# A change to a kernel

A Trainium2 kernel in Tile for eight cores. Each change is traced through the code before it is run; then its result is given, and at the end why.

## The inputs

From the reference program:

~~~python
kernel_name = 'mk_seq_preln_d1_jaxref_r8_fae5c9'
_drawn_inputs = setup_float32
def setup_float32(seed: int=0):
    np.random.seed(seed)
    _w = jnp.asarray
    def _L0_attn_setup():
        import math
        import jax, jax.numpy as jnp
        import numpy as np
        B, T, D = (2, 256, 256)
        H = 16
        HD = D // H
        key = jax.random.key(0)
        k1, k2, k3 = jax.random.split(key, 3)
        x = jax.random.normal(k1, (B, T, D), dtype=jnp.float32)
        w_attn = jax.random.normal(k2, (D, 3 * D), dtype=jnp.float32) * (1.0 / math.sqrt(D))
        w_proj = jax.random.normal(k3, (D, D), dtype=jnp.float32) * (1.0 / math.sqrt(D))
        return {'x': x, 'w_attn': w_attn, 'w_proj': w_proj}
    _L0_attn_in = _L0_attn_setup()
    def _L0_ffn_setup():
        import jax, jax.numpy as jnp
        import numpy as np
        from jax import lax
        H = 256
        I = 128
        E = 32
        K = 4
        SH_I = 256
        EPS = 1e-06
        def _rmsnorm(x, w, eps=EPS):
            var = jnp.mean(jnp.square(x.astype(jnp.float32)), axis=-1, keepdims=True)
            return (x * lax.rsqrt(var + eps)).astype(x.dtype) * w
        key = jax.random.key(0)
        ks = jax.random.split(key, 8)
        s = lambda d: 1.0 / np.sqrt(d)
        return {'x': jax.random.normal(ks[0], (2, 256, H), jnp.float32), 'norm_w': jnp.ones((H,), jnp.float32), 'router_w': jax.random.normal(ks[1], (E, H), jnp.float32) * s(H), 'w1': jax.random.normal(ks[2], (E, H, 2 * I), jnp.float32) * s(H), 'w2': jax.random.normal(ks[3], (E, I, H), jnp.float32) * s(I), 'sg': jax.random.normal(ks[4], (H, SH_I), jnp.float32) * s(H), 'su': jax.random.normal(ks[5], (H, SH_I), jnp.float32) * s(H), 'sd': jax.random.normal(ks[6], (SH_I, H), jnp.float32) * s(SH_I)}
    _L0_ffn_in = _L0_ffn_setup()
    _d = {'L0_attn_x': _L0_attn_in['x'], 'L0_attn_w_attn': _L0_attn_in['w_attn'], 'L0_attn_w_proj': _L0_attn_in['w_proj'], 'L0_ffn_norm_w': _L0_ffn_in['norm_w'], 'L0_ffn_router_w': _L0_ffn_in['router_w'], 'L0_ffn_w1': _L0_ffn_in['w1'], 'L0_ffn_w2': _L0_ffn_in['w2'], 'L0_ffn_sg': _L0_ffn_in['sg'], 'L0_ffn_su': _L0_ffn_in['su'], 'L0_ffn_sd': _L0_ffn_in['sd']}
    _x0 = _d['L0_attn_x']
    _d['L0_attn_x'] = jax.random.normal(jax.random.fold_in(jax.random.key(0), 1), (1, 1024, 256), dtype=_x0.dtype)
    del _x0
    return _d
def setup_float32(seed=0):
    import zlib
    import numpy as np
    out = dict(_drawn_inputs(seed))
    spreads = {'L0_ffn_norm_w': (1.0, 0.2)}
    factors = {}
    for name, (base, spread) in spreads.items():
        noise = np.random.default_rng([zlib.crc32(name.encode()), seed]).standard_normal(out[name].shape)
        drawn = base * np.exp(spread * noise) if base else spread * noise
        out[name] = jnp.asarray(drawn.astype(out[name].dtype))
    for name, factor in factors.items():
        out[name] = (out[name] * factor).astype(out[name].dtype)
    return out
def setup_inputs():
    return {k: jnp.asarray(v).astype(jnp.bfloat16) for k, v in setup_float32(0).items()}
~~~

## The kernel

This version passes the check below.

~~~python
from concourse import mybir
import concourse.bass as bass
ACT = mybir.ActivationFunctionType
ALU = mybir.AluOpType
BF = mybir.dt.bfloat16
F32 = mybir.dt.float32
G8 = [list(range(8))]
E = 32
def input_shard_spec():
    return {"L0_attn_x": (None, ("core_a", "core_b", "hbm"), None)}
def kernel(tc, ins, outs):
    nc = tc.nc
    x, wat, wpr = ins["L0_attn_x"], ins["L0_attn_w_attn"], ins["L0_attn_w_proj"]
    out = outs[0]
    PE, DVE, POOL, SP = mybir.EngineType.PE, mybir.EngineType.DVE, mybir.EngineType.Pool, mybir.EngineType.SP
    ACTE = mybir.EngineType.Activation
    from contextlib import ExitStack
    with ExitStack() as es:
        cst = es.enter_context(tc.sbuf_pool(name="cst", bufs=1))
        wk = es.enter_context(tc.sbuf_pool(name="wk", bufs=1))
        rot = es.enter_context(tc.sbuf_pool(name="rot", bufs=3))
        pms = es.enter_context(tc.psum_pool(name="pms", bufs=1))
        pacc = es.enter_context(tc.psum_pool(name="pacc", bufs=1))
        es2 = es.enter_context(ExitStack())
        pbig = es2.enter_context(tc.psum_pool(name="pbig", bufs=2))
        es.enter_context(tc.manual_schedule(engines={PE, DVE, POOL, ACTE, SP}))
        xs = cst.tile([128, 256], BF, name="xs")
        nc.sync.dma_start(out=xs[:], in_=x[0])
        watt = cst.tile([128, 2, 768], BF, name="watt")
        nc.scalar.dma_start(out=watt[:], in_=wat[:, :].rearrange("(k p) c -> p k c", p=128))
        rws = cst.tile([E, 256], BF, name="rws")
        nc.sync.dma_start(out=rws[:], in_=ins["L0_ffn_router_w"][:, :])
        nw = cst.tile([128, 2], BF, name="nw")
        nc.sync.dma_start(out=nw[:], in_=ins["L0_ffn_norm_w"][:].rearrange("(k p) -> p k", p=128))
        wpro = cst.tile([128, 2, 256], BF, name="wpro")
        nc.sync.dma_start(out=wpro[:], in_=wpr[:, :].rearrange("(k p) c -> p k c", p=128))
        wd = []
        def wload(o, i, after=None):
            d = nc.sync.dma_start(out=o, in_=i)
            if after is None and len(wd) >= 10:
                after = wd[-4]
            if after is not None:
                tc.add_manual_dep(d.ins, after.ins.name, mybir.DependencyInfo(
                    mybir.DependencyClass.Sync, mybir.DependencyReason.DATA), reason="pace")
            wd.append(d)
        w1 = cst.tile([128, E + 2, 2, 256], BF, name="w1")
        w2 = cst.tile([128, E + 2, 256], BF, name="w2")
        sg = ins["L0_ffn_sg"][:, :].rearrange("(k p) (s c) -> p s k c", p=128, s=2)
        su = ins["L0_ffn_su"][:, :].rearrange("(k p) (s c) -> p s k c", p=128, s=2)
        for s in range(2):
            wload(w1[:, s, :, 0:128], sg[:, s])
            wload(w1[:, s, :, 128:256], su[:, s])
        w1v = ins["L0_ffn_w1"][:, :, :].rearrange("e (k p) c -> p e k c", p=128)
        w2v = ins["L0_ffn_w2"][:, :, :].rearrange("e p c -> p e c")
        wload(w1[:, 2:4], w1v[:, 0:2])
        wload(w2[:, 0:2, :], ins["L0_ffn_sd"][:, :].rearrange("(s p) c -> p s c", p=128))
        wsrc = cst.tile([128, 512], BF, name="wsrc")
        nc.vector.memset(wsrc[:], 0.0)
        wps = pacc.tile([128, 512], F32, name="wps", tag="macc")
        wpst = [wps]
        def warm_pe(n):
            for _ in range(n):
                nc.tensor.matmul(wpst[0][:, 0:256], wsrc[:, 0:128], wsrc[:, 0:256], start=True, stop=True)
        warm_pe(16)
        ident = cst.tile([128, 128], BF, name="ident")
        nc.gpsimd.memset(ident[:], 0.0)
        nc.gpsimd.affine_select(out=ident[:], in_=ident[:], pattern=[[-1, 128]], compare_op=ALU.not_equal,
                                fill=1.0, base=0, channel_multiplier=1)
        mhalf = cst.tile([128, 1], F32, name="mhalf")
        nc.gpsimd.memset(mhalf[:], -0.5)
        cmask = cst.tile([128, 128], BF, name="cmask")
        nc.gpsimd.memset(cmask[:], 3e38)
        nc.gpsimd.affine_select(out=cmask[:], in_=cmask[:], pattern=[[1, 128]], compare_op=ALU.is_ge,
                                fill=0.0, base=0, channel_multiplier=-1)
        hsel = cst.tile([128, 8], BF, name="hsel")
        nc.gpsimd.memset(hsel[:], 1.0)
        nc.gpsimd.affine_select(out=hsel[:], in_=hsel[:], pattern=[[-16, 8]], compare_op=ALU.is_ge,
                                fill=0.0, base=0, channel_multiplier=1)
        nc.gpsimd.affine_select(out=hsel[:], in_=hsel[:], pattern=[[16, 8]], compare_op=ALU.is_ge,
                                fill=0.0, base=15, channel_multiplier=-1)
        vaug = wk.tile([128, 8, 2, 17], BF, name="vaug")
        nc.vector.memset(vaug[:], 1.0)
        qka = wk.tile([64, 2, 8, 128], BF, name="qka")
        nc.vector.memset(qka[0:33, 1].bitcast(F32), 1.0019378662109375)
        nc.vector.memset(qka[0:33, 0], 0.0)
        warm = cst.tile([1, 1], F32, name="warm")
        nc.scalar.activation(warm[:], mhalf[0:1, :], ACT.Exp)
        def tile_on(sl, shape, dt, name):
            return wk.tile([128] + shape, dt, name=name)[sl]
        def ln_stats(src, sl, nm, mul=1.0, eps=1e-5):
            st = tile_on(sl, [6], F32, f"st{nm}")
            nc.vector.bn_stats(st, src)
            mv = tile_on(sl, [2], F32, f"mv{nm}")
            nc.vector.bn_aggr(mv, st)
            ve = tile_on(sl, [1], F32, f"ve{nm}")
            nc.vector.tensor_scalar(ve, mv[:, 1:2], mul, eps, ALU.mult, ALU.add)
            r = tile_on(sl, [1], F32, f"r{nm}")
            nc.gpsimd.tensor_tensor(r, ve, mhalf[sl, :], ALU.pow)
            return mv, r
        mv0, r0 = ln_stats(xs[:], slice(0, 128), "0")
        chunks = [(0, 4), (4, 8)]
        xrx = wk.tile([128, 256], BF, name="xrx")
        nrx = wk.tile([128, 8], BF, name="nrx")
        yr = [wk.tile([128, 2, 8, 16], BF, name=f"yr{ci}") for ci in range(2)]
        oc = [[wk.tile([128, 2, 256], BF, name=f"oc{ci}{h}") for h in range(2)] for ci in range(2)]
        for t in yr:
            nc.vector.memset(t[:], 0.0)
        cc = es.enter_context(tc.collective(
            replica_groups=G8, shared_outs=[qka[:], vaug[:], xrx[:], nrx[:]] + [t[:] for t in yr] + [t[:] for ts in oc for t in ts], sems=10))
        sqk, sv, sx, sy0, sy1, sf, *so = cc.sems
        sy, so = (sy0, sy1), (so[0:2], so[2:4])
        inc = cc.remote_dma_broadcast_einops(xrx[:], xs[:], remote_sem=sx, rearrange="R (S i) d -> S (R i) d",
                                             sizes=dict(S=8))
        cc.wait_inc(sx, inc, acquire=[xrx[:]])
        xn = wk.tile([128, 256], BF, name="xn")
        nc.vector.tensor_scalar(xn[:], xs[:], mv0[:, 0:1], r0[:, 0:1], ALU.subtract, ALU.mult)
        xnT = wk.tile([128, 2, 128], BF, name="xnT")
        tp = pms.tile([128, 2, 128], BF, name="tp", tag="ms")
        for k in range(2):
            nc.tensor.transpose(tp[:, k, :], xn[:, k * 128:(k + 1) * 128], ident[:])
        nc.vector.tensor_copy(xnT[:], tp[:])
        qkp = [pbig.tile([128, 2, 128], F32, name=f"qkp{g}", tag="big") for g in range(2)]
        vp = pms.tile([128, 256], F32, name="vp", tag="gb")
        for g in range(2):
            for s in range(2):
                c0 = s * 256 + g * 128
                for k in range(2):
                    nc.tensor.matmul(qkp[g][:, s, :], watt[:, k, c0:c0 + 128], xnT[:, k, :], start=k == 0, stop=k == 1)
        for k in range(2):
            nc.tensor.matmul(vp[:], xnT[:, k, :], watt[:, k, 512:768], start=k == 0, stop=k == 1)
        warm_pe(6)
        qk = [wk.tile([128, 2, 128], BF, name=f"qk{g}") for g in range(2)]
        nc.vector.tensor_copy(qk[0][:], qkp[0][:])
        nc.scalar.copy(qk[1][:], qkp[1][:])
        vs = wk.tile([128, 256], BF, name="vs")
        evac = nc.scalar.copy(vs[:], vp[:])
        wload(w1[:, 4:6], w1v[:, 2:4], after=evac)
        def w1load(b0, b1):
            for b in range(b0, b1, 2):
                wload(w1[:, 2 + b:4 + b], w1v[:, b:b + 2])
        def w2load(b0, b1):
            for b in range(b0, b1, 4):
                wload(w2[:, 2 + b:6 + b], w2v[:, b:b + 4])
        w1load(4, 16)
        w2load(0, 8)
        w1load(16, 24)
        w2load(8, 16)
        w1load(24, 32)
        w2load(16, 32)
        inc = 0
        for g in range(2):
            inc += cc.remote_dma_broadcast_einops(qka[32 * g + 1:32 * g + 17], qk[g][:], remote_sem=sqk,
                                                  rearrange="R (S p) a t -> S p a R t")
        cc.wait_inc(sqk, inc, acquire=[qka[:]])
        inc = cc.remote_dma_broadcast_einops(vaug[:, :, :, 0:16], vs[:].rearrange("t (g s d) -> t g s d", g=2, s=8),
                                             remote_sem=sv, rearrange="R t g S d -> S t R g d")
        cc.wait_inc(sv, inc, acquire=[vaug[:]])
        nps = pms.tile([128, 2, 2, 8], F32, name="nps", tag="ms")
        sq = wk.tile([128, 2, 2, 128], BF, name="sq")
        for g in range(2):
            nc.vector.tensor_tensor(sq[:, g], qk[g][:], qk[g][:], ALU.mult)
            for a in range(2):
                nc.tensor.matmul(nps[:, g, a, :], sq[:, g, a, :], hsel[:], start=True, stop=True)
        nmax = wk.tile([128, 1], BF, name="nmax")
        nc.vector.tensor_reduce(nmax[:], nps[:], mybir.AxisListType.XYZ, ALU.max)
        inc = cc.remote_dma_broadcast_einops(nrx[:].rearrange("p (r f) -> p r f", f=1), nmax[:], remote_sem=sf,
                                             repeat="R p f -> S p R f")
        cc.wait_inc(sf, inc, acquire=[nrx[:]])
        pads = [dict((nm, wk.tile([128] + sh, BF, name=f"{nm}{ci}")) for nm, sh in (
            ("yT", [2, 128]), ("xc", [256]), ("rd", [64]), ("hT", [2, 128]), ("gt", [128]), ("yT2", [2, 128])))
            for ci in range(2)]
        for p in pads:
            for t in p.values():
                nc.gpsimd.memset(t[:], 0.0)
        rwT = cst.tile([128, 2, E], BF, name="rwT")
        tpr = pms.tile([128, 2, E], BF, name="tpr", tag="ms")
        for k in range(2):
            nc.tensor.transpose(tpr[:, k, :], rws[:, k * 128:(k + 1) * 128], ident[0:E, 0:E])
        nc.vector.tensor_scalar(rwT[:], tpr[:], 0.5, None, ALU.mult)
        yps = {}
        sps, allpt, ran, exped, masked, summed = {}, {}, [], set(), set(), set()
        def scores(ci, kb):
            u = (ci, kb)
            qa, qb = chunks[ci]
            q0 = max(qa, kb)
            N = (qb - q0) * 128
            sp = sps[u] = pbig.tile([128, 2, 512], F32, name="sp", tag="big")
            for h in range(2):
                r = slice(32 * h, 32 * h + 17)
                nc.tensor.matmul(sp[:, h, 0:N], qka[r, 1, kb, :], qka[r, 0, q0:qb, :], start=True, stop=True)
            ran.append(u)
        def exps(ci, kb):
            u = (ci, kb)
            qa, qb = chunks[ci]
            N = (qb - max(qa, kb)) * 128
            if u not in allpt:
                allpt[u] = rot.tile([128, 2, 512], BF, name="pt", tag="pt", bufs=6)
            nc.scalar.activation(allpt[u][:, :, 0:N], sps[u][:, :, 0:N], ACT.Exp, scale=0.25)
            exped.add(u)
        def mask(ci, kb):
            u = (ci, kb)
            if kb >= chunks[ci][0]:
                nc.vector.tensor_tensor(allpt[u][:, :, 0:128], allpt[u][:, :, 0:128],
                                        cmask[:].unsqueeze(1).broadcast_to([128, 2, 128]), ALU.min)
            masked.add(u)
        def values(ci, kb):
            u = (ci, kb)
            qa, qb = chunks[ci]
            q0 = max(qa, kb)
            if ci not in yps:
                yps[ci] = pacc.tile([128, qb - qa, 2, 17], F32, name=f"yps{ci}", tag="yacc")
            for qt in range(q0, qb):
                for h in range(2):
                    nc.tensor.matmul(yps[ci][:, qt - qa, h, :], allpt[u][:, h, (qt - q0) * 128:(qt - q0 + 1) * 128],
                                     vaug[:, kb, h, :], start=kb == 0 and qt == qa and h == 0, stop=kb == qt,
                                     skip_group_check=True)
            summed.add(u)
        ys = {}
        def yout(ci):
            qa, qb = chunks[ci]
            nq = qb - qa
            rec = wk.tile([128, nq, 2, 1], F32, name=f"rec{ci}")
            nc.vector.reciprocal(rec[:], yps[ci][:, :, :, 16:17])
            y = ys[ci] = wk.tile([128, nq, 2, 16], BF, name=f"y{ci}")
            nc.vector.tensor_tensor(y[:], yps[ci][:, :, :, 0:16], rec[:].broadcast_to([128, nq, 2, 16]), ALU.mult)
        def ysend(ci):
            qa, qb = chunks[ci]
            y = ys[ci]
            inc = 0
            for g in range(2):
                inc += cc.remote_dma_broadcast_einops(yr[ci][16 * qa:16 * qb, g], y[:, :, g, :], remote_sem=sy[ci],
                                                      rearrange="R (S i) q d -> S (q i) R d", sizes=dict(S=8))
            cc.wait_inc(sy[ci], inc, acquire=[yr[ci][:]])
        def guard(step):
            if step == 3:
                red = gd["red"] = wk.tile([128, 1], BF, name="red")
                nc.vector.tensor_reduce(red[:], nrx[:], mybir.AxisListType.X, ALU.max)
            elif step == 4:
                rps = gd["rps"] = pms.tile([1, 128], F32, name="rps", tag="ms")
                nc.tensor.matmul(rps[:], gd["red"][:], ident[:], start=True, stop=True)
            elif step == 5:
                m1 = wk.tile([1, 1], F32, name="m1")
                nc.vector.tensor_reduce(m1[:], gd["rps"][:], mybir.AxisListType.X, ALU.max)
                fl = gd["fl"] = wk.tile([1, 1], mybir.dt.int32, name="fl")
                nc.vector.tensor_scalar(fl[:], m1[:], 280.0, None, ALU.is_gt)
            elif step == 6:
                gd["rv"] = nc.values_load(gd["fl"][:], engines=[PE, DVE, POOL, ACTE])
            else:
                gd["done"] = True
                with tc.If(gd["rv"] > 0):
                    shift()
                    for u in list(ran):
                        again(*u)
        def bank(h):
            return (pms if h == 0 else pacc).tile([128, 4, 128], F32, name=f"fb{h}", tag=("gb", "macc")[h])
        def shift():
            qmask = wk.tile([128, 128], F32, name="qmask")
            nc.gpsimd.memset(qmask[:], 3e38)
            nc.gpsimd.affine_select(out=qmask[:], in_=qmask[:], pattern=[[-1, 128]], compare_op=ALU.is_ge,
                                    fill=-1e30, base=0, channel_multiplier=1)
            mx = wk.tile([128, 2, 16], F32, name="mx")
            nc.gpsimd.memset(mx[:], -3e38)
            for h in range(2):
                r = slice(32 * h, 32 * h + 17)
                for qt in range(8):
                    for b in range(qt // 4 + 1):
                        sp = bank(b)
                        w = min(4, qt + 1 - 4 * b)
                        nc.tensor.matmul(sp[:, 0:w, :], qka[r, 0, qt, :], qka[r, 1, 4 * b:4 * b + w, :], start=True, stop=True)
                        if b == qt // 4:
                            nc.vector.tensor_tensor(sp[:, qt % 4, :], sp[:, qt % 4, :], qmask[:], ALU.min)
                        nc.vector.tensor_reduce(mx[:, b, 8 * h + qt:8 * h + qt + 1], sp[:, 0:w, :],
                                                mybir.AxisListType.XY, ALU.max)
            nc.vector.tensor_tensor(mx[:, 0], mx[:, 0], mx[:, 1], ALU.max)
            nmx = wk.tile([128, 16], BF, name="nmx")
            nc.vector.tensor_scalar(nmx[:], mx[:, 0], -1.0, None, ALU.mult)
            for h in range(2):
                for b in range(2):
                    sp = bank(b)
                    row = slice(32 * h, 32 * h + 1)
                    for t in range(4):
                        c = 8 * h + 4 * b + t
                        nc.tensor.matmul(sp[row, t, :], nmx[:, c:c + 1], ident[:], start=True, stop=True)
                    nc.vector.tensor_copy(qka[row, 0, 4 * b:4 * b + 4, :], sp[row])
        def again(ci, kb):
            u = (ci, kb)
            qa, qb = chunks[ci]
            q0 = max(qa, kb)
            n = qb - q0
            for h in range(2):
                r = slice(32 * h, 32 * h + 17)
                sp = bank(h)[:, 0:n, :] if u in exped else sps[u][:, h, 0:n * 128]
                nc.tensor.matmul(sp, qka[r, 1, kb, :], qka[r, 0, q0:qb, :], start=True, stop=True)
                if u in exped:
                    nc.scalar.activation(allpt[u][:, h, 0:n * 128], sp, ACT.Exp, scale=0.25)
            if u in masked:
                mask(*u)
            if u in summed:
                values(*u)
        gd = {}
        units = [(ci, kb) for ci, (qa, qb) in enumerate(chunks) for kb in range(qb)]
        st = [dict(), dict()]
        def pre(ci):
            c = st[ci]
            qa, qb = chunks[ci]
            T = (qb - qa) * 16
            sl = slice(16 * qa, 16 * qb)
            idt = ident[sl, sl]
            yT = pads[ci]["yT"]
            tp = pms.tile([128, 2, T], F32, name="tpy", tag="ms")
            for g in range(2):
                nc.tensor.matmul(tp[:, g, :], yr[ci][:, g], ident[:, sl], start=True, stop=True)
            yield "T1"
            nc.vector.tensor_copy(yT[:, :, sl], tp[:])
            yield "T1c"
            ppt = pms.tile([128, 256], F32, name="pp", tag="ms")
            pp = ppt[sl]
            for g in range(2):
                nc.tensor.matmul(ppt[:], yT[:, g, :], wpro[:, g, :], start=g == 0, stop=g == 1)
            x1 = tile_on(sl, [256], F32, f"x1{ci}")
            yield "T2"
            nc.vector.tensor_tensor(x1, pp, xrx[sl], ALU.add)
            yield "x1"
            s6 = tile_on(sl, [6], F32, f"s6{ci}")
            nc.vector.bn_stats(s6, x1)
            yield "bn"
            mv = tile_on(sl, [2], F32, f"mvc{ci}")
            nc.vector.bn_aggr(mv, s6)
            ve2 = tile_on(sl, [2], F32, f"ve2{ci}")
            r2 = tile_on(sl, [2], F32, f"r2{ci}")
            nc.vector.tensor_scalar(ve2[:, 0:1], mv[:, 1:2], 1.0 + 1e-6, 1e-11, ALU.mult, ALU.add)
            c["rs"] = sl, x1, mv, ve2, r2
            yield "ag"
            nc.gpsimd.tensor_tensor(r2[:, 0:1], ve2[:, 0:1], mhalf[sl, :], ALU.pow)
            yield "pw"
            xc = pads[ci]["xc"]
            nc.vector.tensor_scalar(xc[sl], x1, mv[:, 0:1], None, ALU.subtract)
            yield "xc"
            rd = pads[ci]["rd"]
            nc.vector.tensor_scalar(rd[sl], idt, r2[:, 0:1], None, ALU.mult)
            yield "h0"
            tph = pms.tile([128, 2, T], F32, name="tph", tag="ms")
            for k in range(2):
                nc.tensor.matmul(tph[:, k, :], xc[:, k * 128:(k + 1) * 128], rd[:], start=True, stop=True)
            yield "T3"
            hT = pads[ci]["hT"]
            c["hT"] = hT[:, :, sl]
            nc.vector.tensor_tensor(c["hT"], tph[:], nw[:].unsqueeze(2).broadcast_to([128, 2, T]), ALU.mult)
            yield "hT"
            lpt = pms.tile([128, E], F32, name="lp", tag="ms")
            lp = lpt[sl]
            for k in range(2):
                nc.tensor.matmul(lpt[:], hT[:, k, :], rwT[:, k, :], start=k == 0, stop=k == 1)
            yield "rt"
            top = tile_on(sl, [8], F32, f"top{ci}")
            nc.vector.max(top, lp)
            yield "tp"
            th = tile_on(sl, [E], F32, f"th{ci}")
            nc.scalar.activation(th, lp, ACT.Tanh, bias=top[:, 0:1], scale=-1.0)
            yield "ex"
            sel = tile_on(sl, [E], F32, f"sel{ci}")
            nc.vector.tensor_scalar(sel, lp, top[:, 3:4], None, ALU.is_ge)
            yield "mk"
            ex = tile_on(sl, [E], F32, f"ex{ci}")
            nc.vector.tensor_scalar(ex, th, 1.0, None, ALU.add)
            nc.vector.reciprocal(ex, ex)
            gs = tile_on(sl, [1], F32, f"gs{ci}")
            gm = tile_on(sl, [E], F32, f"gm{ci}")
            nc.vector.scalar_tensor_tensor(gm, ex, 0.5, sel, ALU.subtract, ALU.mult, accum_out=gs)
            gr = tile_on(sl, [1], F32, f"gr{ci}")
            nc.vector.reciprocal(gr, gs)
            gt = pads[ci]["gt"]
            nc.vector.tensor_scalar(gt[sl, 0:E], gm, gr[:, 0:1], None, ALU.mult)
            yield "gt"
            tg = pms.tile([128, T], F32, name="tg", tag="ms")
            nc.tensor.matmul(tg[:], gt[:], ident[:, sl], start=True, stop=True)
            yield "T5"
            gT = c["gT"] = wk.tile([128, T], BF, name=f"gT{ci}")
            nc.vector.tensor_copy(gT[:], tg[:])
            yield "gT"
        def residual(ci):
            c = st[ci]
            sl, x1, mv, ve2, r2 = c["rs"]
            nc.gpsimd.tensor_scalar(ve2[:, 1:2], mv[:, 1:2], 1e-5, None, ALU.add)
            nc.gpsimd.tensor_tensor(r2[:, 1:2], ve2[:, 1:2], mhalf[sl, :], ALU.pow)
            res = c["res"] = tile_on(sl, [256], F32, f"res{ci}")
            nc.gpsimd.tensor_scalar(res, x1, mv[:, 0:1], r2[:, 1:2], ALU.subtract, ALU.mult)
            nc.gpsimd.tensor_tensor(res, res, x1, ALU.add)
        GE = 8
        groups = [(0, 2)] + [(e, min(GE, E + 2 - e)) for e in range(2, E + 2, GE)]
        bufs = [dict() for _ in range(10)]
        pmoe = []
        def moe_up(g):
            ci, gi = seq[g]
            e, n = groups[gi]
            if not pmoe:
                es2.close()
                pmoe.append(es2.enter_context(tc.psum_pool(name="pmoe", bufs=2)))
            gu = [pmoe[0].tile([128, GE, 64], F32, name=f"gu{s}", tag=f"gu{s}") for s in range(2)]
            bufs[g]["gu"] = gu
            for s in range(2):
                for j in range(n):
                    for k in range(2):
                        nc.tensor.matmul(gu[s][:, j, :], w1[:, e + j, k, s * 128:(s + 1) * 128], st[ci]["hT"][:, k],
                                         start=k == 0, stop=k == 1)
        def moe_silu(g):
            n, b = groups[seq[g][1]][1], bufs[g]
            b["a"] = rot.tile([128, GE, 64], BF, name="a", tag="a", bufs=4)
            nc.scalar.activation(b["a"][:, 0:n], b["gu"][0][:, 0:n], ACT.Silu)
        def moe_gates(g):
            ci, gi = seq[g]
            e, n = groups[gi]
            b = bufs[g]
            pool, tag = ((pms, "gb"), (pacc, "yacc"))[gi % 2]
            gb = b["gb"] = pool.tile([128, GE, 64], F32, name="gb", tag=tag)
            for j in range(n):
                i = e - 2 + j
                nc.tensor.matmul(gb[:, j, :], ident[:, i:i + 1].broadcast_to([128, 128]), st[ci]["gT"][:],
                                 start=True, stop=True)
        def moe_gcopy(g):
            n, b = groups[seq[g][1]][1], bufs[g]
            b["gbs"] = rot.tile([128, GE, 64], BF, name="gbs", tag="gbs", bufs=4)
            nc.scalar.copy(b["gbs"][:, 0:n], b["gb"][:, 0:n])
        def moe_mul(g):
            n, b = groups[seq[g][1]][1], bufs[g]
            a = b["a"][:, 0:n]
            nc.vector.tensor_tensor(a, a, b["gu"][1][:, 0:n], ALU.mult)
        def moe_gmul(g):
            n, b = groups[seq[g][1]][1], bufs[g]
            a = b["a"][:, 0:n]
            nc.vector.tensor_tensor(a, a, b["gbs"][:, 0:n], ALU.mult)
        def moe_down(g):
            ci, gi = seq[g]
            a = bufs[g]["a"]
            c = st[ci]
            e, n = groups[gi]
            if gi == 0:
                c["yacc"] = pacc.tile([128, 2, 64], F32, name=f"yacc{ci}", tag="macc")
            for j in range(n):
                for d in range(2):
                    nc.tensor.matmul(c["yacc"][:, d, :], w2[:, e + j, d * 128:(d + 1) * 128], a[:, j, :],
                                     start=e + j == 0 and d == 0, stop=e + j == E + 1, skip_group_check=True)
        def fin(ci):
            c = st[ci]
            qa, qb = chunks[ci]
            nq = qb - qa
            T = nq * 16
            sl = slice(16 * qa, 16 * qb)
            yT2 = pads[ci]["yT2"]
            nc.vector.tensor_copy(yT2[:, :, sl], c["yacc"][:])
            yield "f1"
            tpt = pms.tile([128, 256], F32, name="tpo", tag="ms")
            tpo = tpt[sl]
            for d in range(2):
                nc.tensor.matmul(tpt[:, d * 128:(d + 1) * 128], yT2[:, d, :], ident[:], start=True, stop=True)
            yield "f2"
            o = tile_on(sl, [256], BF, f"o{ci}")
            nc.vector.tensor_tensor(o, tpo, c["res"], ALU.add)
            yield "f3"
            for h in range(2):
                inc = cc.remote_dma_broadcast_einops(oc[ci][h][:], o[32 * h:32 * h + 32], remote_sem=so[ci][h],
                                                     repeat="R (q i) d -> S (R i) q d", sizes=dict(q=2))
                cc.wait_inc(so[ci][h], inc, acquire=[oc[ci][h][:]])
                q0 = qa + 2 * h
                nc.sync.dma_start(out=out[0, q0 * 128:(q0 + 2) * 128, :].rearrange("(q p) d -> p q d", p=128),
                                  in_=oc[ci][h][:])
            yield "f4"
        ng = len(groups)
        seq = [(ci, gi) for ci in range(2) for gi in range(ng)]
        unit_ops = dict(S=scores, E=exps, M=mask, V=values)
        chunk_ops = dict(n=yout, x=ysend)
        moe_ops = dict(u=moe_up, t=moe_silu, g=moe_gates, c=moe_gcopy, m=moe_mul, q=moe_gmul, d=moe_down)
        chains = {"a": pre(0), "b": pre(1), "A": fin(0), "B": fin(1)}
        def run(words):
            for w in words.split():
                if w[2:] == "rs":
                    residual("ab".index(w[0]))
                elif ":" in w:
                    got = next(chains[w[0]])
                    assert got == w[2:], (got, w)
                elif w[0] == "G":
                    guard(int(w[1:]))
                elif w[0] == "P":
                    nc.scalar.activation(warm[:], mhalf[0:1, :], ACT.Silu)
                elif w[0] == "W":
                    if "done" in gd and len(wpst) == 1:
                        wpst.insert(0, pacc.tile([128, 512], F32, name="wps2", tag="macc"))
                    warm_pe(int(w[1:]))
                elif w[0] in unit_ops:
                    unit_ops[w[0]]("AB".index(w[1]), int(w[2:]))
                elif w[0] in chunk_ops:
                    chunk_ops[w[0]]("AB".index(w[1]))
                else:
                    moe_ops[w[0]](int(w[1:]))
        run("""SA0 SA1 EA0 EA1 W1 G3 G4 G5 W8 SA2 MA0 VA0 W4 SA3 MA1 EA2 G6 EA3 MA2 SB0 G7 MA3 VA1 VA2 VA3 nA W4
               SB1 EB0 EB1 SB2 W2 W5 EB2 SB3 VB0 xA a:T1 VB1 SB4 a:T1c a:T2 a:x1 a:bn a:ag a:pw W2 EB3 EB4 SB5 W1
               W2 a:xc EB5 MB5 SB6 VB2 W1 SB7 a:h0 W1 EB6 EB7 W3 P a:T3 MB4 MB6 MB7 VB3 VB4 VB5 VB6 a:hT VB7 a:rt
               a:tp a:ex nB a:mk u0 t0 u1 m0 u2 t1 a:gt a:T5 d0 a:gT xB b:T1 g1 m1 g2 b:T1c t2 m2 b:T2 c1 b:x1 b:bn
               b:ag u3 c2 q2 g3 b:pw b:xc t3 g4 u4 q1 b:h0 m3 c3 b:T3 b:hT d1 d2 q3 c4 t4 m4 b:rt u5 b:tp b:ex q4
               b:mk d3 u6 t5 m5 u7 t6 b:gt b:T5 b:gT t7 d4 g6 c6 g7 m6 u8 c7 t8 A:f1 d5 m7 g8 q7 u9 c8 t9 g9 q6 d6
               m8 q8 d7 d8 c9 m9 q9 a:rs A:f2 A:f3 b:rs d9 B:f1 B:f2 A:f4 B:f3 B:f4""")
~~~

## The check

Each version is built for the chip and then run in the instruction-level simulator with its race detector on. The run must end, and the outputs must be finite and agree with the reference within bounds. A version can fail by a data race, a semaphore race, a deadlock, NaN or inf, wrong values, a read of memory that it has not written, or a refusal by the build. The simulator fills memory that was never written with NaN and refuses most reads of bytes that still belong to an earlier tile. Tile gives a tile its slot at its first write; tiles of one tag take their slots in the order in which the code first writes them, while other ready work may be reordered; a deadlock over slots is found when the kernel is built.

## Change 1, to the kernel above

~~~diff
--- before.py
+++ after.py
@@ -37,7 +37,7 @@
         wd = []
         def wload(o, i, after=None):
             d = nc.sync.dma_start(out=o, in_=i)
-            if after is None and len(wd) >= 10:
+            if after is None and len(wd) >= 9:
                 after = wd[-4]
             if after is not None:
                 tc.add_manual_dep(d.ins, after.ins.name, mybir.DependencyInfo(
@@ -53,7 +53,6 @@
         w1v = ins["L0_ffn_w1"][:, :, :].rearrange("e (k p) c -> p e k c", p=128)
         w2v = ins["L0_ffn_w2"][:, :, :].rearrange("e p c -> p e c")
         wload(w1[:, 2:4], w1v[:, 0:2])
-        wload(w2[:, 0:2, :], ins["L0_ffn_sd"][:, :].rearrange("(s p) c -> p s c", p=128))
         wsrc = cst.tile([128, 512], BF, name="wsrc")
         nc.vector.memset(wsrc[:], 0.0)
         wps = pacc.tile([128, 512], F32, name="wps", tag="macc")
@@ -80,6 +79,9 @@
                                 fill=0.0, base=15, channel_multiplier=-1)
         vaug = wk.tile([128, 8, 2, 17], BF, name="vaug")
         nc.vector.memset(vaug[:], 1.0)
+        yr = [wk.tile([128, 2, 8, 16], BF, name=f"yr{ci}") for ci in range(2)]
+        for t in yr:
+            nc.vector.memset(t[:], 0.0)
         qka = wk.tile([64, 2, 8, 128], BF, name="qka")
         nc.vector.memset(qka[0:33, 1].bitcast(F32), 1.0019378662109375)
         nc.vector.memset(qka[0:33, 0], 0.0)
@@ -98,26 +100,26 @@
             nc.gpsimd.tensor_tensor(r, ve, mhalf[sl, :], ALU.pow)
             return mv, r
         mv0, r0 = ln_stats(xs[:], slice(0, 128), "0")
+        xc0 = wk.tile([128, 256], BF, name="xc0")
+        nc.vector.tensor_scalar(xc0[:], xs[:], mv0[:, 0:1], None, ALU.subtract)
         chunks = [(0, 4), (4, 8)]
         xrx = wk.tile([128, 256], BF, name="xrx")
         nrx = wk.tile([128, 8], BF, name="nrx")
-        yr = [wk.tile([128, 2, 8, 16], BF, name=f"yr{ci}") for ci in range(2)]
-        oc = [[wk.tile([128, 2, 256], BF, name=f"oc{ci}{h}") for h in range(2)] for ci in range(2)]
-        for t in yr:
-            nc.vector.memset(t[:], 0.0)
+        pieces = ((2, 2), (1, 1, 1, 1))
+        oc = [[wk.tile([128, n, 256], BF, name=f"oc{ci}{h}") for h, n in enumerate(pieces[ci])] for ci in range(2)]
         cc = es.enter_context(tc.collective(
-            replica_groups=G8, shared_outs=[qka[:], vaug[:], xrx[:], nrx[:]] + [t[:] for t in yr] + [t[:] for ts in oc for t in ts], sems=10))
+            replica_groups=G8, shared_outs=[qka[:], vaug[:], xrx[:], nrx[:]] + [t[:] for t in yr] + [t[:] for ts in oc for t in ts], sems=12))
         sqk, sv, sx, sy0, sy1, sf, *so = cc.sems
-        sy, so = (sy0, sy1), (so[0:2], so[2:4])
+        sy, so = (sy0, sy1), (so[0:2], so[2:])
         inc = cc.remote_dma_broadcast_einops(xrx[:], xs[:], remote_sem=sx, rearrange="R (S i) d -> S (R i) d",
                                              sizes=dict(S=8))
         cc.wait_inc(sx, inc, acquire=[xrx[:]])
-        xn = wk.tile([128, 256], BF, name="xn")
-        nc.vector.tensor_scalar(xn[:], xs[:], mv0[:, 0:1], r0[:, 0:1], ALU.subtract, ALU.mult)
+        rd0 = wk.tile([128, 128], BF, name="rd0")
+        nc.vector.tensor_scalar(rd0[:], ident[:], r0[:, 0:1], None, ALU.mult)
         xnT = wk.tile([128, 2, 128], BF, name="xnT")
-        tp = pms.tile([128, 2, 128], BF, name="tp", tag="ms")
+        tp = pms.tile([128, 2, 128], F32, name="tp", tag="ms")
         for k in range(2):
-            nc.tensor.transpose(tp[:, k, :], xn[:, k * 128:(k + 1) * 128], ident[:])
+            nc.tensor.matmul(tp[:, k, :], xc0[:, k * 128:(k + 1) * 128], rd0[:], start=True, stop=True)
         nc.vector.tensor_copy(xnT[:], tp[:])
         qkp = [pbig.tile([128, 2, 128], F32, name=f"qkp{g}", tag="big") for g in range(2)]
         vp = pms.tile([128, 256], F32, name="vp", tag="gb")
@@ -130,11 +132,12 @@
             nc.tensor.matmul(vp[:], xnT[:, k, :], watt[:, k, 512:768], start=k == 0, stop=k == 1)
         warm_pe(6)
         qk = [wk.tile([128, 2, 128], BF, name=f"qk{g}") for g in range(2)]
-        nc.vector.tensor_copy(qk[0][:], qkp[0][:])
-        nc.scalar.copy(qk[1][:], qkp[1][:])
+        nc.scalar.copy(qk[0][:], qkp[0][:])
+        nc.vector.tensor_copy(qk[1][:], qkp[1][:])
         vs = wk.tile([128, 256], BF, name="vs")
         evac = nc.scalar.copy(vs[:], vp[:])
-        wload(w1[:, 4:6], w1v[:, 2:4], after=evac)
+        wload(w2[:, 0:2, :], ins["L0_ffn_sd"][:, :].rearrange("(s p) c -> p s c", p=128), after=evac)
+        wload(w1[:, 4:6], w1v[:, 2:4])
         def w1load(b0, b1):
             for b in range(b0, b1, 2):
                 wload(w1[:, 2 + b:4 + b], w1v[:, b:b + 2])
@@ -306,6 +309,10 @@
             T = (qb - qa) * 16
             sl = slice(16 * qa, 16 * qb)
             idt = ident[sl, sl]
+            ppt = pms.tile([128, 256], F32, name="pp", tag="gb")
+            pp = ppt[sl]
+            nc.tensor.matmul(ppt[:], ident[:], xrx[:], start=True, stop=False)
+            yield "xi"
             yT = pads[ci]["yT"]
             tp = pms.tile([128, 2, T], F32, name="tpy", tag="ms")
             for g in range(2):
@@ -313,16 +320,13 @@
             yield "T1"
             nc.vector.tensor_copy(yT[:, :, sl], tp[:])
             yield "T1c"
-            ppt = pms.tile([128, 256], F32, name="pp", tag="ms")
-            pp = ppt[sl]
             for g in range(2):
-                nc.tensor.matmul(ppt[:], yT[:, g, :], wpro[:, g, :], start=g == 0, stop=g == 1)
+                nc.tensor.matmul(ppt[:], yT[:, g, :], wpro[:, g, :], start=False, stop=g == 1)
             x1 = tile_on(sl, [256], F32, f"x1{ci}")
+            c["x1"] = x1, pp
             yield "T2"
-            nc.vector.tensor_tensor(x1, pp, xrx[sl], ALU.add)
-            yield "x1"
             s6 = tile_on(sl, [6], F32, f"s6{ci}")
-            nc.vector.bn_stats(s6, x1)
+            nc.vector.bn_stats(s6, pp)
             yield "bn"
             mv = tile_on(sl, [2], F32, f"mvc{ci}")
             nc.vector.bn_aggr(mv, s6)
@@ -334,7 +338,7 @@
             nc.gpsimd.tensor_tensor(r2[:, 0:1], ve2[:, 0:1], mhalf[sl, :], ALU.pow)
             yield "pw"
             xc = pads[ci]["xc"]
-            nc.vector.tensor_scalar(xc[sl], x1, mv[:, 0:1], None, ALU.subtract)
+            nc.vector.tensor_scalar(xc[sl], pp, mv[:, 0:1], None, ALU.subtract)
             yield "xc"
             rd = pads[ci]["rd"]
             nc.vector.tensor_scalar(rd[sl], idt, r2[:, 0:1], None, ALU.mult)
@@ -457,13 +461,15 @@
             o = tile_on(sl, [256], BF, f"o{ci}")
             nc.vector.tensor_tensor(o, tpo, c["res"], ALU.add)
             yield "f3"
-            for h in range(2):
-                inc = cc.remote_dma_broadcast_einops(oc[ci][h][:], o[32 * h:32 * h + 32], remote_sem=so[ci][h],
-                                                     repeat="R (q i) d -> S (R i) q d", sizes=dict(q=2))
+            q0 = 0
+            for h, n in enumerate(pieces[ci]):
+                inc = cc.remote_dma_broadcast_einops(oc[ci][h][:], o[16 * q0:16 * (q0 + n)], remote_sem=so[ci][h],
+                                                     repeat="R (q i) d -> S (R i) q d", sizes=dict(q=n))
                 cc.wait_inc(so[ci][h], inc, acquire=[oc[ci][h][:]])
-                q0 = qa + 2 * h
-                nc.sync.dma_start(out=out[0, q0 * 128:(q0 + 2) * 128, :].rearrange("(q p) d -> p q d", p=128),
-                                  in_=oc[ci][h][:])
+                nc.sync.dma_start(
+                    out=out[0, (qa + q0) * 128:(qa + q0 + n) * 128, :].rearrange("(q p) d -> p q d", p=128),
+                    in_=oc[ci][h][:])
+                q0 += n
             yield "f4"
         ng = len(groups)
         seq = [(ci, gi) for ci in range(2) for gi in range(ng)]
@@ -473,7 +479,9 @@
         chains = {"a": pre(0), "b": pre(1), "A": fin(0), "B": fin(1)}
         def run(words):
             for w in words.split():
-                if w[2:] == "rs":
+                if w[2:] == "x1":
+                    nc.vector.tensor_copy(*st["ab".index(w[0])]["x1"])
+                elif w[2:] == "rs":
                     residual("ab".index(w[0]))
                 elif ":" in w:
                     got = next(chains[w[0]])
@@ -492,10 +500,10 @@
                     chunk_ops[w[0]]("AB".index(w[1]))
                 else:
                     moe_ops[w[0]](int(w[1:]))
-        run("""SA0 SA1 EA0 EA1 W1 G3 G4 G5 W8 SA2 MA0 VA0 W4 SA3 MA1 EA2 G6 EA3 MA2 SB0 G7 MA3 VA1 VA2 VA3 nA W4
-               SB1 EB0 EB1 SB2 W2 W5 EB2 SB3 VB0 xA a:T1 VB1 SB4 a:T1c a:T2 a:x1 a:bn a:ag a:pw W2 EB3 EB4 SB5 W1
-               W2 a:xc EB5 MB5 SB6 VB2 W1 SB7 a:h0 W1 EB6 EB7 W3 P a:T3 MB4 MB6 MB7 VB3 VB4 VB5 VB6 a:hT VB7 a:rt
-               a:tp a:ex nB a:mk u0 t0 u1 m0 u2 t1 a:gt a:T5 d0 a:gT xB b:T1 g1 m1 g2 b:T1c t2 m2 b:T2 c1 b:x1 b:bn
-               b:ag u3 c2 q2 g3 b:pw b:xc t3 g4 u4 q1 b:h0 m3 c3 b:T3 b:hT d1 d2 q3 c4 t4 m4 b:rt u5 b:tp b:ex q4
-               b:mk d3 u6 t5 m5 u7 t6 b:gt b:T5 b:gT t7 d4 g6 c6 g7 m6 u8 c7 t8 A:f1 d5 m7 g8 q7 u9 c8 t9 g9 q6 d6
-               m8 q8 d7 d8 c9 m9 q9 a:rs A:f2 A:f3 b:rs d9 B:f1 B:f2 A:f4 B:f3 B:f4""")
+        run("""SA0 G3 G4 G5 SA1 EA0 SA2 EA1 MA0 VA0 SA3 EA2 EA3 G6 MA1 MA2 SB0 VA1 MA3 VA2 VA3 G7 nA xA SB1 a:xi
+               EB0 SB2 EB1 SB3 VB0 a:T1 EB2 SB4 a:T1c a:T2 EB3 EB4 SB5 a:bn a:ag a:pw EB5 VB1 SB6 SB7 MB4 a:xc a:h0
+               VB2 MB5 EB6 MB6 a:T3 EB7 VB3 VB4 VB5 a:hT MB7 a:rt a:x1 VB6 VB7 a:tp a:ex nB u0 a:mk a:gt P u1 a:T5
+               b:xi t0 m0 d0 xB a:gT b:T1 b:T1c g1 t1 c1 b:T2 u2 m1 u3 a:rs b:bn b:ag b:pw b:xc b:x1 b:h0 b:T3 g2
+               g3 t2 q1 m2 d1 t3 c2 b:hT m3 u4 u5 q2 c3 b:rt t4 g4 t5 q3 c4 m4 d2 d3 b:tp b:ex q4 u6 m5 b:mk b:gt
+               t6 u7 b:T5 d4 b:gT g6 g7 m6 t7 m7 c6 c7 u8 g8 q6 A:f1 d5 q7 b:rs t8 c8 m8 q8 u9 g9 t9 m9 c9 q9 A:f2
+               d6 d7 A:f3 d8 d9 B:f1 B:f2 B:f3 A:f4 B:f4""")
~~~

### Trace

Step 1. Hunks in order.
- `len(wd) >= 9`: the pacing threshold of the weight loads.
- The `w2[:, 0:2, :]` load leaves the head. `yr` and its memsets move up.
- `xc0` is added. `pieces` splits `oc[1]` into four [128,1,256] tiles. `sems` goes from 10 to 12 and `so[2:]` takes the rest.
- `xn` with transposes becomes `rd0` with matmuls into an F32 `tp` (tag "ms").
- The `qk` copies swap engines. The `sd` load takes `after=evac`, and `w1[:, 4:6]` loses it.
- In `pre`, `ppt` moves from "ms" to "gb" and is opened by `ident` times `xrx`. `x1` becomes a copy made by the word `x1`; statistics and `xc` read `pp`.
- `fin` loops over `pieces`. `run` handles `x1`. The word string is new and has no W words.

Step 2. Loads. Five are in `wd` before `evac`. `sd` is index 5 and carries the edge; `w1[:, 4:6]` is index 6, with len 6 below 9 and no edge. Does anything need that edge? It writes bytes that no other load writes, and `moe_up` reads them as `w1` through a tile dependency. Load index 9 waits for `wd[5]`, index 10 for `wd[6]`: always an earlier entry, so there is no cycle. `w2[:, 0:2]` has its load before `d0` in the code.

Step 3. Semaphores. `sqk, sv, sx, sy0, sy1, sf` take 6, leaving 6. `so[0:2]` gives two and `so[2:]` four, matching pieces (2,2) and (1,1,1,1). Each is used by one broadcast and one wait.

Step 4. Does the new transpose give the same layout? `matmul(tp[:, k, :], xc0[:, k block], rd0)` computes xc0ᵀ·diag(r0): [feature, token], each token scaled by its r0. That is the old `xnT`, with r0 rounded to bf16, about 0.2 percent, the form that `rd` already takes later. `tp` in F32 is 1 KiB, one bank. The second start=True clears the bank's bits, but the Trainium skill's PSUM page says bits and not data, and k=0 is finished. Operands are bf16 in SBUF; `mv0`, `r0` and `ident` are written earlier. Values close.

Step 5. `ppt` accumulation. `xi` has start=True over all 128 rows and 256 columns; the two `wpro` matmuls have start=False and the last stops. Could another write fall in that bank between them? Tag "gb" has one slot, used by `vp`, `fb0` and even-gi `moe_gates`. `fb0` occurs only in G7, before `a:xi`. For chunk a no gate word stands between `a:xi` and `a:x1`; for b, only g1, which is gi=1 and goes to "yacc". So the bits survive, and the result is xrx plus projection. Rows outside `sl` take xrx plus zeros, unread. `xrx` is acquired on `sx` far earlier, and the read is tracked under that tile.

Step 6. Slot "gb" in code order: `vp`, `fb0`, pp a, pp b, g2, g4, g7, g9. pp a's last reader is `a:x1`, before `b:xi`. pp b's readers end at `b:x1`; `g2` follows `b:h0 b:T3`. c2 precedes g4, c4 precedes g7, c7 precedes g9. No first write stands ahead of its release.

Step 7. Is `x1` written before use? `c["x1"] = x1, pp` gives `tensor_copy(x1, pp)`, destination first. `a:x1` precedes `a:rs`, and `b:x1` precedes `b:rs`; the Pool ops then read SBUF only. `bn_stats` and the `xc` subtraction read one fp32 PSUM tensor on the Vector engine, which the PSUM page allows. `c["res"]` for a exists before `A:f3`, for b before `B:f3`.

Step 8. Yield order is xi T1 T1c T2 bn ag pw xc h0 T3 hT rt tp ex mk gt T5 gT. The a words follow it, with `a:x1` handled apart after `a:rt`; the b words do too, with `b:x1` after `b:xc`. No assertion trips.

Step 9. "ms" has one slot. `rps` is read in G5 before `a:T1`. `lp` is read by tp, ex and mk, all before T5. `a:gT` reads `tg` before `b:T1`; `b:gT` precedes `A:f2`; `A:f3` precedes `B:f2`. Closed by word order.

Step 10. "big" with two slots: SA2 follows EA0, SA3 EA1, SB0 EA2, SB1 EA3, SB2 EB0, SB3 EB1, SB4 EB2, SB5 EB3, SB6 EB4, SB7 EB5. `u0` closes the pool after EB7. "pt" with six: EB2 reuses A0, EB5 reuses A3, EB6 reuses B0 after VB0, EB7 reuses B1 after VB1. Every diagonal mask comes before its values: MA0 to MA3 and MB4 to MB7.

Step 11. G7 now has A0 to A3 all in `summed`. Would a replay add to the old sums? `values(0,0)` starts with start=True, which clears the bank's bits, so the remaining columns are overwritten and A1 to A3 add afterwards in `ran` order. `nA` comes after G7. B0 is not exped, so `again` rewrites its still live `sps`, and EB0 follows. On this path nothing is stale.

Step 12. "yacc": nA precedes VB0; nB precedes g1; c1 precedes g3, c3 precedes g6, c6 precedes g8. "macc": warm tile, `fb1`, then yacc0 at d0; `A:f1` precedes d5. No W word remains, so `wps2` is never made.

Step 13. `gu` with two slots per tag: u2 after t0 and m0, u3 after t1 and m1, u4 after t2 and m2, u5 after m3 and `b:hT`, u6 after t4 and m4, u7 after t5 and m5, u8 after t6 and m6, u9 after t7 and m7. "a" with four: t4 after d0, t5 after d1, t6 after d2, t7 after d3, t8 after d4, t9 after d5. "gbs": c6 after q1, c7 after q2, c8 after q3, c9 after q4. Each q precedes its d, and each t and c its m and q. d4 precedes `A:f1`, d9 `B:f1`.

Step 14. Output. For ci=1, h=3: q0=3, rows `o[48:64]`, destination rows (4+3)*128 to 1024. For ci=0, h=1: q0=2, `o[32:64]`, rows 256 to 512. With q=1 the pattern gives [128,1,256], the shape of `oc`. Broadcast internals are not printed.

Step 15. Early G3 puts a wait for `nrx` on the Vector queue and G4 one on TensorE. Every core sends `nmax` from code ahead of these, so the cores do not wait in a ring. `yr` memsets still precede the collective's opening. SBUF grows by 256 bytes for `rd0`.

Step 16. No fault was found. The riskiest access is the long-lived `ppt` in "gb", held from `xi` to `x1`; it is closed by `b:x1` standing before `g2` and G7 before `a:xi`. Remaining doubt lies in the q=1 broadcast and the handling of the split accumulation group. The forecast is a pass.

Verdict before the run: it passes the check (chance of passing: 85 in 100).

### Result

The version passed the check.

## Why change 1 passed

A near version deadlocked:

~~~text
concourse.bass_interp.DeadlockException: Deadlock detected!
Tile gb_819 (needed by I-820, InstMatmult from kernel.py::422) is waiting for a slot of tag 'gb' (without tag= or offset=, a tile's tag is its name) of pool 'pms' (bufs=1); all of that tag's slots are held by pp_804.
If the tiles on a line above must be live at the same time, raise bufs= for their tag or give some of them another tag.
Core 0, ins I-821, InstMatmult from kernel.py::422 deadlocked waiting for instruction I-820, InstMatmult from kernel.py::422 to start in instruction I-821
[cut]
~~~

From that version to this one:

~~~diff
--- before.py
+++ after.py
@@ -501,9 +501,9 @@
                 else:
                     moe_ops[w[0]](int(w[1:]))
-        run("""SA0 SA1 EA0 EA1 W1 G3 G4 G5 W8 SA2 MA0 VA0 W4 SA3 MA1 EA2 G6 EA3 MA2 SB0 G7 MA3 VA1 VA2 VA3 nA W4
-               SB1 EB0 EB1 SB2 W2 W5 EB2 SB3 VB0 xA a:xi a:T1 VB1 SB4 a:T1c a:T2 a:bn a:ag a:pw W2 EB3 EB4 SB5 W1
-               W2 a:xc a:x1 EB5 MB5 SB6 VB2 W1 SB7 a:h0 W1 EB6 EB7 W3 P a:T3 MB4 MB6 MB7 VB3 VB4 VB5 VB6 a:hT VB7
-               a:rt a:tp a:ex nB a:mk u0 t0 u1 m0 u2 t1 a:gt a:T5 d0 a:gT xB b:xi b:T1 g1 m1 g2 b:T1c t2 m2 b:T2 c1
-               b:bn b:ag u3 c2 q2 g3 b:pw b:xc b:x1 t3 g4 u4 q1 b:h0 m3 c3 b:T3 b:hT d1 d2 q3 c4 t4 m4 b:rt u5 b:tp
-               b:ex q4 b:mk d3 u6 t5 m5 u7 t6 b:gt b:T5 b:gT t7 d4 g6 c6 g7 m6 u8 c7 t8 A:f1 d5 m7 g8 q7 u9 c8 t9
-               g9 q6 d6 m8 q8 d7 d8 c9 m9 q9 a:rs A:f2 A:f3 b:rs d9 B:f1 B:f2 A:f4 B:f3 B:f4""")
+        run("""SA0 G3 G4 G5 SA1 EA0 SA2 EA1 MA0 VA0 SA3 EA2 EA3 G6 MA1 MA2 SB0 VA1 MA3 VA2 VA3 G7 nA xA SB1 a:xi
+               EB0 SB2 EB1 SB3 VB0 a:T1 EB2 SB4 a:T1c a:T2 EB3 EB4 SB5 a:bn a:ag a:pw EB5 VB1 SB6 SB7 MB4 a:xc a:h0
+               VB2 MB5 EB6 MB6 a:T3 EB7 VB3 VB4 VB5 a:hT MB7 a:rt a:x1 VB6 VB7 a:tp a:ex nB u0 a:mk a:gt P u1 a:T5
+               b:xi t0 m0 d0 xB a:gT b:T1 b:T1c g1 t1 c1 b:T2 u2 m1 u3 a:rs b:bn b:ag b:pw b:xc b:x1 b:h0 b:T3 g2
+               g3 t2 q1 m2 d1 t3 c2 b:hT m3 u4 u5 q2 c3 b:rt t4 g4 t5 q3 c4 m4 d2 d3 b:tp b:ex q4 u6 m5 b:mk b:gt
+               t6 u7 b:T5 d4 b:gT g6 g7 m6 t7 m7 c6 c7 u8 g8 q6 A:f1 d5 q7 b:rs t8 c8 m8 q8 u9 g9 t9 m9 c9 q9 A:f2
+               d6 d7 A:f3 d8 d9 B:f1 B:f2 B:f3 A:f4 B:f4""")
~~~

The place most easily broken is the long hold on tag "gb" of `pms`, which has `bufs=1`. `ppt` is now first written at `xi` and is read until `x1`, with the `wpro` matmuls of `T2` in between. `moe_gates` takes the same tag for even `gi`.

In the near version the words ran `b:xi b:T1 g1 m1 g2 b:T1c t2 m2 b:T2`, with `b:x1` later still. The message says that gb_819, needed by I-820, waits while pp_804 holds the slot, and that I-821 waits for I-820 to start. A tile named `gb` comes from `moe_gates`, and the first of these on tag "gb" in that string is that of `g2`. Tiles of a tag are first written in code order, and chunk a's `ppt` is followed on the tag by chunk b's, so the holder in front of `g2` is chunk b's `ppt`. The matmuls of `b:T2` are written after `g2` for the same engine under `manual_schedule`. So `g2` needs `b:x1`, `b:x1` needs `b:T2`, and `b:T2` stands behind `g2`.

In the passing string `b:T2`, `b:bn`, `b:xc` and `b:x1` all precede `g2`, and only `g1`, which uses "yacc", falls within the hold. Chunk a's hold meets no gate word, and `G7`, which uses "gb" for `fb0`, precedes `a:xi`. The deciding rule, one slot that is freed only after its last reader, comes from the code's `bufs=1` and the message.

The trace in hindsight. Steps 5 and 6 decided it: they bounded each `ppt` hold and placed `g2` after `b:h0 b:T3`, the very order that the near version lacked. The result settles the doubts of step 16 for the check: the one-tile broadcast with `q=n` and the accumulation group opened at `xi` and continued with `start=False` were both accepted, with values in bounds. Step 14 rested on broadcast internals that are not printed. The guard's replay in step 11 was built; whether its arm was taken is not shown, so that path counts as not run. The chip is not run.

To carry over. When a change opens an accumulation early in a one-slot PSUM tag under `manual_schedule`, list every word between its first write and last read, and check that no other tile of that tag is first written there ahead of the matmuls, or any other work, that the last read has to wait for.
